# A change to a kernel

A Trainium2 kernel in raw Bass. Each change is traced through the code before it is run; then its result is given, and at the end why.

## The inputs

From the reference program:

~~~python
kernel_name = 'mk_decoder_preln_d4_seqx_r8_af9fd2'
~~~

The reference program's inputs, by name, type and shape:

~~~text
x: float32 [4, 256, 128]
ctx_768: float32 [4, 1601, 96]
mask_BxS_bf1: bool [4, 256]
mask_BxS2_bf1: bool [4, 1601]
L0_attn_Wq: float32 [128, 128]
L0_attn_Wk: float32 [128, 128]
L0_attn_Wv: float32 [128, 128]
L0_attn_Wo: float32 [128, 128]
L0_attn_ln_g: float32 [128]
L0_attn_ln_b: float32 [128]
L0_attn_head_scales: float32 [8]
L0_attn_head_dirs: float32 [8, 3]
L0_xattn_Wq: float32 [128, 1024]
L0_xattn_Wk: float32 [96, 1024]
L0_xattn_Wv: float32 [96, 1024]
L0_xattn_Wout: float32 [1024, 128]
L0_xattn_bout: float32 [128]
L0_ffn_w1: float32 [512, 128]
L0_ffn_b1: float32 [512]
L0_ffn_w2: float32 [128, 512]
L0_ffn_b2: float32 [128]
L1_attn_W_qkv: float32 [384, 128]
L1_attn_W_out: float32 [128, 128]
L1_xattn_Wq: float32 [128, 128]
L1_xattn_bq: float32 [128]
L1_xattn_Wk: float32 [96, 128]
L1_xattn_bk: float32 [128]
L1_xattn_Wv: float32 [96, 128]
L1_xattn_bv: float32 [128]
L1_xattn_Wo: float32 [128, 128]
L1_xattn_bo: float32 [128]
L1_ffn_gate_w: float32 [16, 128]
L1_ffn_w1: float32 [16, 128, 512]
L1_ffn_w2: float32 [16, 512, 128]
L2_attn_Wq1: float32 [128, 128]
L2_attn_Wq2: float32 [128, 128]
L2_attn_Wk1: float32 [128, 128]
L2_attn_Wk2: float32 [128, 128]
L2_attn_Wv: float32 [128, 256]
L2_attn_Wc: float32 [256, 128]
L2_attn_lq1: float32 [16, 8]
L2_attn_lk1: float32 [16, 8]
L2_attn_lq2: float32 [16, 8]
L2_attn_lk2: float32 [16, 8]
L2_xattn_Wq: float32 [128, 128]
L2_xattn_Wk: float32 [96, 128]
L2_xattn_Wv: float32 [96, 128]
L2_xattn_W_film_in: float32 [128, 256]
L2_xattn_b_film_in: float32 [256]
L2_xattn_W_film_out: float32 [128, 256]
L2_xattn_b_film_out: float32 [256]
L2_xattn_g_norm_in: float32 [128]
L2_xattn_b_norm_in: float32 [128]
L2_xattn_g_norm_out: float32 [128]
L2_xattn_b_norm_out: float32 [128]
L2_xattn_g_ffn: float32 [128]
L2_xattn_b_ffn: float32 [128]
L2_xattn_W1: float32 [128, 512]
L2_xattn_b1: float32 [512]
L2_xattn_W2: float32 [512, 128]
L2_xattn_b2: float32 [128]
L2_xattn_log_dt: float32 [128]
L2_xattn_A_re: float32 [128, 64]
L2_xattn_A_im: float32 [128, 64]
L2_xattn_C_re: float32 [128, 64]
L2_xattn_C_im: float32 [128, 64]
L2_xattn_D_skip: float32 [128]
L2_xattn_mod_gate: float32 []
L2_ffn_conv_w: float32 [128, 128, 3]
L2_ffn_conv_b: float32 [128]
L2_ffn_wqkv: float32 [384, 128]
L2_ffn_bqkv: float32 [384]
L2_ffn_wo: float32 [128, 128]
L2_ffn_bo: float32 [128]
L2_ffn_ln1_g: float32 [128]
L2_ffn_ln1_b: float32 [128]
L2_ffn_gate_w: float32 [128, 8]
L2_ffn_gate_b: float32 [8]
L2_ffn_w1: float32 [8, 128, 512]
L2_ffn_b1: float32 [8, 512]
L2_ffn_w2: float32 [8, 512, 128]
L2_ffn_b2: float32 [8, 128]
L2_ffn_ln2_g: float32 [128]
L2_ffn_ln2_b: float32 [128]
L3_attn_ln1_w: float32 [128]
L3_attn_ln1_b: float32 [128]
L3_attn_ln2_w: float32 [128]
L3_attn_ln2_b: float32 [128]
L3_attn_modr_w1: float32 [128, 32]
L3_attn_modr_b1: float32 [32]
L3_attn_modr_w2: float32 [32, 1]
L3_attn_modr_b2: float32 [1]
L3_attn_m_in_w: float32 [128, 512]
L3_attn_m_conv_w: float32 [256, 4]
L3_attn_m_conv_b: float32 [256]
L3_attn_m_xproj_w: float32 [256, 33]
L3_attn_m_out_w: float32 [256, 128]
L3_attn_moe_r_w: float32 [128, 8]
L3_attn_moe_r_b: float32 [8]
L3_attn_moe_w1: float32 [8, 128, 512]
L3_attn_moe_b1: float32 [8, 512]
L3_attn_moe_w2: float32 [8, 512, 128]
L3_attn_moe_b2: float32 [8, 128]
L3_xattn_W_d2v: float32 [128, 96]
L3_xattn_b_d2v: float32 [128]
L3_xattn_W_img: float32 [128, 128]
L3_xattn_b_img: float32 [128]
L3_xattn_W_txt: float32 [128, 128]
L3_xattn_b_txt: float32 [128]
L3_xattn_W_att0: float32 [64, 128]
L3_xattn_b_att0: float32 [64]
L3_xattn_W_att1: float32 [64, 128]
L3_xattn_b_att1: float32 [64]
L3_xattn_W_f1: float32 [512, 256]
L3_xattn_b_f1: float32 [512]
L3_xattn_W_f2: float32 [128, 512]
L3_xattn_b_f2: float32 [128]
L3_ffn_ln1_g: float32 [128]
L3_ffn_ln1_b: float32 [128]
L3_ffn_ln2_g: float32 [128]
L3_ffn_ln2_b: float32 [128]
L3_ffn_Wq: float32 [128, 128]
L3_ffn_bq: float32 [128]
L3_ffn_Wk: float32 [128, 128]
L3_ffn_bk: float32 [128]
L3_ffn_Wv: float32 [128, 128]
L3_ffn_bv: float32 [128]
L3_ffn_Wo: float32 [128, 128]
L3_ffn_bo: float32 [128]
L3_ffn_Wr: float32 [128, 8]
L3_ffn_br: float32 [8]
L3_ffn_e_w1: float32 [8, 128, 512]
L3_ffn_e_b1: float32 [8, 512]
L3_ffn_e_w2: float32 [8, 512, 128]
L3_ffn_e_b2: float32 [8, 128]
~~~

## The kernel

This version passes the check below. Parts that the changes do not touch are left out, as marked.

~~~python
from contextlib import ExitStack, contextmanager
import concourse.bass as bass
import numpy as np
from concourse import mybir
F32 = mybir.dt.float32
BF16 = mybir.dt.bfloat16
U8 = mybir.dt.uint8
I32 = mybir.dt.int32
ALU = mybir.AluOpType
ACT = mybir.ActivationFunctionType
X = mybir.AxisListType.X
RADD = bass.bass_isa.ReduceOp.add
RMAX = bass.bass_isa.ReduceOp.max
P = 128
B, S, C = 4, 256, 128
TILES = B * S // P
TPB = S // P
N = B * S
CTX, CD = 1601, 96
JT = (CTX + P - 1) // P
JLAST = CTX - (JT - 1) * P
# ... lines 22 to 27 left out
        self.nc, self.ctx, self.dram = nc, ctx, dram
# ... lines 29 to 50 left out
        self.ps = ctx.enter_context(nc.psum_tensor("banks", [P, 8, 512], F32))
    def sb(self, name, shape, dt=F32, ctx=None):
        return (ctx or self.ctx).enter_context(self.nc.sbuf_tensor(name, shape, dt))
# ... lines 54 to 73 left out
        self.engine, self.done, self.n = engine, done, 0
# ... lines 75 to 239 left out
def linear_columns(k, jobs, values=None, tiles=TILES, keys=None, beside=None):
# ... lines 241 to 312 left out
def self_attention(k, ctx_name, qT, kT, v, y, heads, dv, causal=True, beside=None):
# ... lines 314 to 325 left out
    with ExitStack() as ctx:
        low = k.sb(ctx_name + "_minus_max", [P, 2, 2, P], ctx=ctx)
        qs = k.sb(ctx_name + "_q_shifted", [P, 2, TPB * P], ctx=ctx)
        probs = k.sb(ctx_name + "_probs", [P, 2, 4, width], ctx=ctx)
        yT = k.sb(ctx_name + "_y_columns", [P, TILES, groups, P], ctx=ctx)
        rden = k.sb(ctx_name + "_reciprocal_sums", [P, TILES, heads], ctx=ctx)
        with k.stage() as (block, signal):
            scanned, reduced, turned, shifted, scored, exped, summed, copied, upright, recip, normed, cleared = (signal() for _ in range(12))
# ... lines 334 to 352 left out
            def _(pe):
# ... lines 354 to 402 left out
                def values(u):
                    b, g, segments = units[u]
                    pe.wait_ge(exped, exponentials * (u + 1))
                    for s, (it, at, count) in enumerate(segments):
                        for j in range(count):
                            for h in range(4):
                                mm = pe.matmul(k.ps[row(h), 4 + s, spare], v[:, b * TPB + j, 4 * g + h, :],
                                               probs[:, u % 2, h, at + j * P:at + (j + 1) * P], start=j == 0, stop=j == count - 1)
                    mm.then_inc(summed, 1)
# ... lines 412 to 430 left out
            def _(act):
                for u, (b, g, segments) in enumerate(units):
                    act.wait_ge(scored, u + 1)
                    if u >= 2:
                        act.wait_ge(summed, u - 1)
                    for bank, h in pairs:
                        act.activation(probs[:, u % 2, h:h + 2], k.ps[:, bank:bank + 2, 0:width], ACT.Exp).then_inc(exped, 1)
                    if not causal:
                        act.activation(probs[:, u % 2], k.ps[:, 4:8, 0:width], ACT.Exp).then_inc(exped, 1)
                    act.wait_ge(summed, u + 1)
                    first, n = b * TPB + segments[0][0], len(segments)
                    act.copy(yT[:, first:first + n, g, :], k.ps[:, 4:4 + n, spare]).then_inc(copied, 1)
# ... lines 443 to 447 left out
            def _(dve):
                dve.memset(low[:], 0.0).then_inc(cleared, 1)
# ... lines 450 to 474 left out
                for t in range(TILES):
                    dve.wait_ge(upright, t + 1)
                    o = k.ps[:, t, 0:BOTH].rearrange("p (h e) -> p h e", e=32)
                    dve.reciprocal(rden[:, t, :], o[:, :, dv]).then_inc(recip, 1)
                    dve.wait_ge(recip, t + 1)
                    dve.tensor_tensor(y[:, t], o[:, :, 0:dv], rden[:, t, :, None].broadcast_to([P, heads, dv]), ALU.mult).then_inc(normed, 1)
def attend_whole_batches(k, ctx_name, qT, kT, v, y, heads, dv):
# ... lines 482 to 484 left out
    with ExitStack() as ctx:
        low = k.sb(ctx_name + "_minus_max", [P, 2, TPB, P], ctx=ctx)
        qs = k.sb(ctx_name + "_q_shifted", [P, 2, S], ctx=ctx)
        probs = k.sb(ctx_name + "_probs", [P, 4, TPB * S], ctx=ctx)
        yT = k.sb(ctx_name + "_y_columns", [P, TILES, groups, P], ctx=ctx)
        rden = k.sb(ctx_name + "_reciprocal_sums", [P, TILES, heads], ctx=ctx)
        with k.stage() as (block, signal):
            scanned, reduced, turned, shifted, scored, exped, summed, copied, upright, recip, normed, cleared = (signal() for _ in range(12))
# ... lines 493 to 505 left out
            def _(pe):
# ... lines 507 to 528 left out
                def values(u):
                    b, g = units[u]
                    pe.wait_ge(exped, 2 * u + 2)
                    for j in range(TPB):
                        for h in range(4):
                            mm = pe.matmul(k.ps[row(h), 4, 0:S], v[:, b * TPB + j, 4 * g + h, :], probs[:, h, whole(j)],
                                           start=j == 0, stop=j == TPB - 1)
                    mm.then_inc(summed, 1)
# ... lines 537 to 552 left out
            def _(act):
                for u, (b, g) in enumerate(units):
                    act.wait_ge(scored, u + 1)
                    act.activation(probs[:, 2:4], k.ps[:, 6:8, :], ACT.Exp).then_inc(exped, 1)
                    act.activation(probs[:, 0:2], k.ps[:, 4:6, :], ACT.Exp).then_inc(exped, 1)
                    act.wait_ge(summed, u + 1)
                    act.copy(yT[:, b * TPB:(b + 1) * TPB, g, :], k.ps[:, 4, 0:S].rearrange("p (t j) -> p t j", t=TPB)).then_inc(copied, 1)
            @block.vector
            def _(dve):
                dve.memset(low[:], 0.0).then_inc(cleared, 1)
# ... lines 563 to 569 left out
                def shift(u):
# ... lines 571 to 573 left out
                    dve.tensor_tensor(qs[:, u % 2, :], queries(u), k.ps[:, 6, 0:S], ALU.add).then_inc(shifted, 1)
# ... lines 575 to 579 left out
                for t in range(TILES):
                    dve.wait_ge(upright, t + 1)
                    o = k.ps[:, t, 0:groups * P].rearrange("p (h e) -> p h e", e=32)
                    dve.reciprocal(rden[:, t, :], o[:, :, dv]).then_inc(recip, 1)
                    dve.wait_ge(recip, t + 1)
                    dve.tensor_tensor(y[:, t], o[:, :, 0:dv], rden[:, t, :, None].broadcast_to([P, heads, dv]), ALU.mult).then_inc(normed, 1)
# ... lines 586 to 602 left out
    return (pad_heads(np.tile(t, (1, 4)).astype(np.float32), d, 1).T for t in (cos, sin))
# ... lines 604 to 638 left out
    at, out = 0, {}
# ... lines 640 to 665 left out
        at = self.layers.index(layer) + 1
# ... lines 667 to 686 left out
def layer0_attention(k):
    H, d, G = 8, 16, 2
    with ExitStack() as ctx:
# ... lines 690 to 699 left out
        values = ValueRows(v, d)
# ... lines 701 to 719 left out
def rotated_columns(k, w, plain, q, kk, scale, values):
    G, HALF = plain.shape[1], 512
# ... lines 722 to 789 left out
def layer2_attention(k):
    H, d, G = 16, 8, 4
    LAMBDA = 0.8 - 0.6 * float(np.exp(-0.3))
    with ExitStack() as ctx:
# ... lines 794 to 799 left out
        values = ValueRows(v, 2 * d)
        normalise_columns(k, k.x, k.z, k.zT, values=values)
# ... lines 802 to 808 left out
        yT = k.sb("L2_yT", [P, 2, N], ctx=ctx)
# ... lines 810 to 812 left out
        with k.stage() as (block, signal):
# ... lines 814 to 824 left out
            def _(dve):
# ... lines 826 to 829 left out
                dve.tensor_reduce(ls[:, 0:2, :], lam[:, 0:2], X, ALU.add).then_inc(sums, 1)
# ... lines 831 to 918 left out
RING = 11
# ... lines 920 to 933 left out
def height(j):
    return min(P, ALL - j * P)
def attend_all_places(k, thirds, rows1, fold_q, fold_v, tail, bufs):
    ring, top, folded_top, greatest, q1, q_thirds, first, yT, gap, recip, over = bufs
    with k.stage() as (block, signal):
        scored, copied, shifted, exped, summed = (signal() for _ in range(5))
# ... lines 940 to 959 left out
        def _(pe):
# ... lines 961 to 985 left out
            def values(s):
                u, js = GROUP[s]
                bank = 4 + u % 2
                pe.wait_ge(exped, s + 1)
                if s == FIRST[u] and u >= 2:
                    pe.wait_ge(combined if u % 2 else evacuated, u // 2)
                for i, j in enumerate(js):
                    mm = pe.matmul(k.ps[0:CW, bank, :], rows1[0:height(j), j, :], ring[0:height(j), s % RING, i, :],
                                   start=s == FIRST[u] and i == 0, stop=s == LAST[u] and i == len(js) - 1)
                mm.then_inc(summed, 1)
# ... lines 996 to 1001 left out
            def mix(n):
                pe.wait_ge(divided, n + 1)
                for a in range(4):
                    mm = pe.matmul(k.ps[:, 7, a * P:(a + 1) * P], yT[0:CD + OVER, a * P:(a + 1) * P], fold_v[:, n // 2, :], start=True, stop=True)
                mm.then_inc(mixed, 1)
            query(0)
            for s in range(len(GROUP) + LAG + 3):
# ... lines 1009 to 1015 left out
                if 0 <= s - LAG - 1 < len(GROUP):
                    values(s - LAG - 1)
# ... lines 1018 to 1021 left out
        def _(act):
# ... lines 1023 to 1036 left out
            def take(s):
                js = GROUP[s][1]
                for p in range(2):
                    act.wait_ge(scored, 2 * s + p + 1)
                    if s >= RING:
                        act.wait_ge(summed, s - RING + 1)
                    pair = js[2 * p:2 * p + 2]
                    r = height(pair[-1])
                    bank = score_bank(s) + 2 * p
                    act.copy(ring[0:r, s % RING, 2 * p:2 * p + len(pair), :], k.ps[0:r, bank:bank + len(pair), :]).then_inc(copied, 1)
# ... lines 1047 to 1065 left out
        def _(dve):
# ... lines 1067 to 1073 left out
            def maximum(s, p):
                u, js = GROUP[s]
                i = s - FIRST[u]
                pair = js[2 * p:2 * p + 2]
                r, m = height(pair[-1]), len(pair)
# ... lines 1079 to 1111 left out
            def evacuate(n):
                dve.wait_ge(summed, LAST[2 * n] + 1)
# ... lines 1114 to 1117 left out
            def combine(n):
                dve.wait_ge(summed, LAST[2 * n + 1] + 1)
# ... lines 1120 to 1122 left out
                dve.tensor_tensor(yT[:], first[:], k.ps[0:CW, 5, :], ALU.add).then_inc(combined, 1)
# ... lines 1124 to 1170 left out
    H = 8
# ... lines 1172 to 1244 left out
def layer0_context(k):
    with k.ahead, ExitStack() as ctx:
# ... lines 1247 to 1249 left out
        bufs = (k.sb("L0x_ring", [P, RING, 4, 512], ctx=ctx), k.sb("L0x_maxima", [P, 2, 2, 512], ctx=ctx),
# ... lines 1251 to 1260 left out
        attend_all_places(k, a.thirds, a.rows1, a.fold_q, a.fold_v, a.tail, bufs)
# ... lines 1262 to 1269 left out
VW = 16
ITEMS = [(it, c, h) for it in range(TPB) for c in range(4) for h in range(4)]
BURSTS = [range(n, min(n + 3, len(ITEMS))) for n in range(0, len(ITEMS), 3)]
X_UNITS = [(b, g) for b in range(B) for g in range(4)]
TICKS = JT * len(X_UNITS)
NB = len(BURSTS)
SCAN_FROM, PART_AT, GATHER_AT, PREPARE_AT, ADD_AT, FLOOR_AT = -5, 6, 6, 7, 8, 9
PARTS_AHEAD = 4 * (B - 1)
KEY_PARTS = ((0, 401), (801, 400))
VALUE_PARTS = (range(0, 8), range(8, JT))
def bursts_in(n):
    u, i = divmod(n - SCAN_FROM, JT)
# ... lines 1282 to 1287 stand in the diff
    if i == FLOOR_AT and u + 1 < len(X_UNITS):
        out.append(("floor", u + 1))
    out += [("pair", p) for p, tiles in enumerate(PAIRS) if tiles[0] == n + 2]
    return out
X_SLOTS = [("values", 0), ("floor", 0), ("pair", 0)]
FIRST_SLOTS = len(X_SLOTS)
X_SLOTS += [slot for n in range(TICKS) for slot in slots_in(n)]
SLOT = {slot: n for n, slot in enumerate(X_SLOTS)}
class FirstKeys:
    def __init__(self, k, ctx, w, context, arrived, k_rows, kT):
        self.k, self.w, self.context, self.arrived, self.k_rows, self.kT = k, w, context, arrived, k_rows, kT
# ... lines 1299 to 1305 left out
    def place(self, act):
        act.wait_ge(self.projected, 1)
        act.activation(self.k_rows[:], self.k.ps[:, 3:7, :].rearrange("p a n -> p (a n)")[:, 0:CTX], ACT.Identity,
                       bias=self.w["bk"]).then_inc(self.placed, 1)
    def spread(self, sp, groups):
        d = 8
        sp.wait_ge(self.placed, 1)
        for g in groups:
            for h in range(4):
                sp.dma_start(self.kT[32 * h:32 * h + d, 0, g, :], self.k_rows[32 * g + d * h:32 * g + d * (h + 1), :]).then_inc(self.here[g], 16)
def attend_clipped(k, w, qT, context, c_sum, marks, limit, pick, y, arrived, first_keys, bufs):
    d, H, G = 8, 16, 4
    k_rows, kT, v, probs, floor, mx, nm, low, qs, yT, rden = bufs
    U = len(X_UNITS)
    with k.stage() as (block, signal):
# ... lines 1321 to 1326 stand in the diff
            return min(P, CTX - j * P)
        def scan_bank(m):
            return 3 if m < NB and m % 2 else 0
        @block.sync
        def _(sp):
            def spread(b):
                sp.wait_ge(part_taken, 4 * (b - 1) + 2)
                if b == 1:
                    sp.wait_ge(cleared, 4)
                for h in range(H):
                    sp.dma_start(kT[32 * (h % 4):32 * (h % 4) + d, b % 2, h // 4, :], k_rows[d * h:d * h + d, :]).then_inc(spread_keys, 16)
            def load(b):
                if b == 2:
                    sp.wait_ge(taken, SLOT[("values", 0)] + 1)
                else:
                    sp.wait_ge(part_taken, 4 * (b - 2))
# ... lines 1343 to 1351 left out
        def _(pe):
            def scan(m):
                u, burst = divmod(m, NB)
# ... lines 1355 to 1361 left out
                if burst == 0 and 2 <= u < PARTS_AHEAD + 2:
                    pe.wait_ge(part_taken, u - 1)
# ... lines 1364 to 1368 left out
                for i, item in enumerate(BURSTS[burst]):
                    it, c, h = ITEMS[item]
                    mm = pe.matmul(k.ps[:, bank + i, 0:WIDE], qT[row(h), g, b * S + it * P:b * S + (it + 1) * P],
                                   kT[row(h), b % 2, g, 400 * c:400 * c + WIDE], start=True, stop=True)
                mm.then_inc(scanned, 1)
            def turn(u):
                pe.wait_ge(clamped, u + 1)
                for it in range(TPB):
                    mm = pe.transpose(k.ps[:, 0, it * P:(it + 1) * P], low[:, u % 2, it, :], k.ident[:])
                mm.then_inc(turned, 1)
            def part_ahead(u):
# ... lines 1380 to 1387 left out
                else:
                    for i, j in enumerate(VALUE_PARTS[g - 2]):
                        mm = pe.matmul(k.ps[0:height(j), 1 + i // 4, i % 4 * P:(i % 4 + 1) * P],
                                       context[:, (b + 1) % 2, j * P:j * P + height(j)], w["v"], start=True, stop=True)
                mm.then_inc(part_made, 1)
            def fill(slot):
                kind, at = slot
                if SLOT[slot]:
                    pe.wait_ge(taken, SLOT[slot])
                if kind == "values":
                    for j in range(JT):
                        mm = pe.matmul(k.ps[0:height(j), 3 + j // 4, j % 4 * P:(j % 4 + 1) * P],
                                       context[:, at % 2, j * P:j * P + height(j)], w["v"], start=True, stop=True)
                elif kind == "floor":
                    pe.wait_ge(shifted, at + 1)
                    for h in range(4):
                        mm = pe.matmul(k.ps[:, 3 + h, 0:S], pick[row(h), :], qs[row(h), at % 2, :], start=True, stop=True)
                else:
                    for i, n in enumerate(PAIRS[at]):
                        u, j = divmod(n, JT)
                        b, g = X_UNITS[u]
                        for h in range(4):
                            mm = pe.matmul(k.ps[0:height(j), 3 + h, i * S:(i + 1) * S], kT[row(h), b % 2, g, j * P:j * P + height(j)],
                                           qs[row(h), u % 2, :], start=True, stop=True)
                mm.then_inc(filled, 1)
            def values(p):
                for i, n in enumerate(PAIRS[p]):
                    u, j = divmod(n, JT)
                    b, g = X_UNITS[u]
                    pe.wait_ge(clipped, n + 1)
                    if j == 0:
                        if b:
                            pe.wait_ge(part_taken, 4 * b)
                        else:
                            pe.wait_ge(taken, SLOT[("values", 0)] + 1)
                        if u:
# ... lines 1424 to 1430 stand in the diff
                scan(m)
            turn(0)
            early = [m for n in range(SCAN_FROM, 0) for m in bursts_in(n)]
            for i, slot in enumerate(X_SLOTS[0:FIRST_SLOTS]):
                fill(slot)
                scan(early[i])
            for m in early[FIRST_SLOTS:]:
                scan(m)
            for n in range(TICKS):
                u, i = divmod(n, JT)
                for m in bursts_in(n):
                    scan(m)
                if i == PREPARE_AT and u + 1 < U:
                    turn(u + 1)
                for slot in slots_in(n):
# ... lines 1446 to 1453 stand in the diff
                    mm = pe.transpose(k.ps[:, t, g * P:(g + 1) * P], yT[:, t, g, :], k.ident[:])
                mm.then_inc(upright, 1)
        @block.scalar
        def _(act):
            def take(slot):
                kind, at = slot
                act.wait_ge(filled, SLOT[slot] + 1)
                if kind == "values":
                    full = JT - 1
                    act.copy(v[:, 0, 0:full, :, 0:d], k.ps[:, 3:7, :].rearrange("p a (j h e) -> p (a j) h e", h=H, e=d)[:, 0:full])
                    act.copy(v[0:JLAST, 0, full, :, 0:d], k.ps[0:JLAST, 6, 0:P].rearrange("p (h e) -> p h e", h=H)).then_inc(taken, 1)
                elif kind == "floor":
                    if at >= 2:
                        act.wait_ge(clipped, JT * (at - 1))
# ... lines 1468 to 1476 stand in the diff
                b, g = X_UNITS[u]
                at = b + 1
                if g == 0:
                    for i in range(G):
                        act.wait_ge(first_keys.here[i], 64)
                    if b:
                        act.wait_ge(spread_keys, 16 * H * b)
                if g == 2:
                    if at == 1:
                        act.wait_ge(cleared, 4)
                    else:
                        act.wait_ge(summed, PAIR[JT * G * (at - 1) - 1] + 1)
                act.wait_ge(part_made, u + 1)
                if g < 2:
                    first, width = KEY_PARTS[g]
                    act.activation(k_rows[:, first:first + 2 * width].rearrange("p (a n) -> p a n", a=2), k.ps[:, 1:3, 0:width],
                                   ACT.Identity, bias=w["bk"]).then_inc(part_taken, 1)
                elif g == 2:
                    act.copy(v[:, at % 2, 0:8, :, 0:d], k.ps[:, 1:3, :].rearrange("p a (j h e) -> p (a j) h e", h=H, e=d)).then_inc(part_taken, 1)
                else:
                    act.copy(v[:, at % 2, 8:JT - 1, :, 0:d], k.ps[:, 1, :].rearrange("p (j h e) -> p j h e", h=H, e=d))
                    act.copy(v[0:JLAST, at % 2, JT - 1, :, 0:d], k.ps[0:JLAST, 2, 0:P].rearrange("p (h e) -> p h e", h=H)).then_inc(part_taken, 1)
            def copy(u):
                b, g = X_UNITS[u]
                act.wait_ge(summed, PAIR[JT * (u + 1) - 1] + 1)
                act.copy(yT[:, TPB * b:TPB * (b + 1), g, :], k.ps[:, 7, 0:S].rearrange("p (t j) -> p t j", t=TPB)).then_inc(copied, 1)
            for slot in X_SLOTS[0:FIRST_SLOTS]:
# ... lines 1504 to 1510 stand in the diff
                if i == PART_AT and u < PARTS_AHEAD:
                    take_part(u)
            copy(U - 1)
        @block.gpsimd
        def _(pool):
            pool.tensor_copy(kT[:, 1, 0:2].rearrange("p g n -> p (g n)"), k.row31[:].broadcast_to([P, 2 * CTX])).then_inc(cleared, 1)
            pool.tensor_copy(kT[:, 1, 2:4].rearrange("p g n -> p (g n)"), k.row31[:].broadcast_to([P, 2 * CTX])).then_inc(cleared, 1)
# ... lines 1518 to 1523 stand in the diff
                u, burst = divmod(m, NB)
                items = BURSTS[burst]
                dve.wait_ge(scanned, m + 1)
                dve.tensor_reduce(mx[:, u % 2, items[0]:items[-1] + 1], k.ps[:, scan_bank(m):scan_bank(m) + len(items), 0:WIDE], X, ALU.max).then_inc(reduced, 1)
            def prepare(u):
                dve.wait_ge(reduced, NB * (u + 1))
                dve.tensor_reduce(nm[:], mx[:, u % 2, :].rearrange("p (i c h) -> p i h c", i=TPB, c=4), X, ALU.max, negate=True).then_inc(gathered, 1)
# ... lines 1531 to 1533 left out
                dve.tensor_scalar(low[:, u % 2, :, 31::32], nm[:], -CLAMP, CLAMP, ALU.max, ALU.min).then_inc(clamped, 1)
            def add(u):
                b, g = X_UNITS[u]
                dve.wait_ge(turned, u + 1)
                if u >= 2:
                    dve.wait_ge(taken, SLOT[("pair", PAIR[JT * (u - 1) - 1])] + 1)
                dve.tensor_tensor(qs[:, u % 2, :].rearrange("p (t j) -> p t j", t=TPB),
                                  qT[:, g, b * S:(b + 1) * S].rearrange("p (t j) -> p t j", t=TPB), k.ps[:, 0, 0:S].rearrange("p (t j) -> p t j", t=TPB), ALU.add).then_inc(shifted, 1)
            def clip(n):
# ... lines 1543 to 1550 stand in the diff
            context_sum(0)
            for m in range(NB):
                reduce_(m)
            prepare(0)
            add(0)
            for n in range(SCAN_FROM, 0):
                for m in bursts_in(n):
                    reduce_(m)
            for n in range(TICKS):
                u, i = divmod(n, JT)
                if i == ADD_AT and u + 1 < U:
                    add(u + 1)
                clip(n)
                for m in bursts_in(n):
                    reduce_(m)
                if i == GATHER_AT and u + 1 < U:
                    prepare(u + 1)
                if i == PREPARE_AT and u % 4 == 2 and u // 4 + 1 < B:
                    context_sum(u // 4 + 1)
            for t in range(TILES):
                dve.wait_ge(upright, t + 1)
                o = k.ps[:, t, :].rearrange("p (h e) -> p h e", e=32)
                dve.reciprocal(rden[:, t, :], o[:, :, d]).then_inc(recip, 1)
                dve.wait_ge(recip, t + 1)
                dve.tensor_tensor(y[:, t], o[:, :, 0:d], rden[:, t, :, None].broadcast_to([P, H, d]), ALU.mult).then_inc(normed, 1)
def layer1_context(k):
    H, d, G = 16, 8, 4
    with ExitStack() as ctx:
# ... lines 1579 to 1586 left out
        mean = k.sb("L1x_value_mean", [P, B, H * d], ctx=ctx)
        U = len(PAIRS)
        marks = k.sb("L1x_marks", [P, U], ctx=ctx)
        nans = k.sb("L1x_nans", [P, U], ctx=ctx)
        flag = k.sb("L1x_flag", [P, 3], ctx=ctx)
        limit = k.sb("L1x_limit", [P, 1], ctx=ctx)
        bq = scaled(k, "L1x_scaled_bias", w["bq"], d ** -0.5, ctx)
# ... lines 1594 to 1600 stand in the diff
                k.sb("L1x_unit_maxima", [P, TPB, 4], ctx=ctx), low, k.sb("L1x_q_shifted", [P, 2, S], ctx=ctx),
                k.sb("L1x_y_columns", [P, TILES, G, P], ctx=ctx), k.sb("L1x_reciprocal", [P, TILES, H], ctx=ctx))
        with k.stage() as (block, signal):
            cleared = signal()
            @block.sync
            def _(sp):
                for b in range(2):
                    sp.dma_start(context[:, b, :], k.dram["context"][b]).then_inc(arrived[b], 16)
            @block.vector
            def _(dve):
                dve.memset(limit[:], -CLAMP)
                dve.memset(low[:], 0.0)
# ... lines 1613 to 1620 left out
            def _(act):
                act.copy(kT[:, 0].rearrange("p g n -> p (g n)"), k.row31[:].broadcast_to([P, G * CTX]))
        first_keys = FirstKeys(k, ctx, w, context, arrived, bufs[0], kT)
        normalise_columns(k, k.x, k.z, k.zT, keys=first_keys)
        linear_columns(k, [(qT[:, g, :], [(w["q"][:, g * P:(g + 1) * P], k.zT)], bq[:, g:g + 1], d ** -0.5, None) for g in range(G)], keys=first_keys)
        attend_clipped(k, w, qT, context, c_sum, marks, limit, pick, y, arrived, first_keys, bufs)
        with k.stage() as (block, signal):
# ... lines 1628 to 1637 left out
            def _(dve):
# ... lines 1639 to 1641 left out
                dve.tensor_reduce(flag[:, 0:1], nans[:], X, ALU.max).then_inc(counted, 1)
# ... lines 1643 to 1671 left out
def ternary_weights(k, layers):
    with k.stage() as (block, signal):
# ... lines 1674 to 1680 left out
        def _(dve):
            step = Steps(dve, own)
            for w, scale, _, _ in layers:
                dve.tensor_reduce(scale[:, 1:2], w, X, ALU.add, apply_absolute_value=True).then_inc(parts, 1)
# ... lines 1685 to 1709 left out
def quantise_rows(k, a, q, width, small, square, scale):
    with k.stage() as (block, signal):
# ... lines 1712 to 1720 left out
        def _(dve):
            step = Steps(dve, own)
            step(dve.tensor_reduce(small[:, 2, :], a[:], X, ALU.max, apply_absolute_value=True))
# ... lines 1724 to 1748 left out
def ternary_layers(k, w, qT, t1, t2, h, hq, small, square, s2):
    F = 4
    down = small[:, 4:8]
    with k.stage() as (block, signal):
# ... lines 1753 to 1790 left out
        def _(dve):
            step = Steps(dve, own)
            def magnitude(t):
                dve.wait_ge(active, t + 1)
                dve.tensor_reduce(down[:, 2, t:t + 1], h[:, t, :], X, ALU.max, apply_absolute_value=True).then_inc(greatest, 1)
# ... lines 1796 to 1834 left out
def elu_plus_one(k, a, low, own_rows, scale):
    first, second = a
    with k.stage() as (block, signal):
        lowered, exped, risen = signal(), signal(), signal()
        parts = [(t, g) for g in range(4) for t in (first, second)]
        @block.scalar
        def _(act):
            for n, (t, g) in enumerate(parts):
                act.wait_ge(lowered, n + 1)
                act.activation(low[:, n, :], low[:, n, :], ACT.Exp).then_inc(exped, 1)
        @block.vector
        def _(dve):
            for n, (t, g) in enumerate(parts):
                dve.tensor_scalar(low[:, n, :], t[:, g, :], 0.0, None, ALU.min).then_inc(lowered, 1)
            for n, (t, g) in enumerate(parts):
                dve.wait_ge(exped, n + 1)
                dve.scalar_tensor_tensor(out=t[:, g, :], in0=t[:, g, :], scalar=0.0, in1=low[:, n, :], op0=ALU.max, op1=ALU.add).then_inc(risen, 1)
# ... lines 1852 to 1854 left out
def linear_attention(k, qT, kT, v, y, blocks, heads, d, bufs):
    weights, yT, den, rden = bufs
# ... lines 1857 to 1860 left out
    with k.stage() as (block, signal):
        scored, masked, summed, copied, upright, floored, recip, normed = (signal() for _ in range(8))
# ... lines 1863 to 1865 left out
        def _(pe):
            def score(u):
# ... lines 1868 to 1871 left out
                for it, j, at in blocks_of:
                    for h in range(4):
                        mm = pe.matmul(k.ps[:, 4 * (u % 2) + h, at * P:(at + 1) * P], kT[row(h), g, b * S + j * P:b * S + (j + 1) * P],
                                       qT[row(h), g, b * S + it * P:b * S + (it + 1) * P], start=True, stop=True)
                mm.then_inc(scored, 1)
            def values(u):
                b, g = units[u]
                pe.wait_ge(masked, u + 1)
                for it, j, at in blocks_of:
                    for h in range(4):
                        mm = pe.matmul(k.ps[row(h), 4 * (u % 2) + it, spare], v[:, b * TPB + j, 4 * g + h, :],
                                       weights[:, u % 2, h, at * P:(at + 1) * P], start=j == 0, stop=j == it)
                mm.then_inc(summed, 1)
# ... lines 1885 to 1895 left out
        def _(act):
            for u, (b, g) in enumerate(units):
                act.wait_ge(summed, u + 1)
                act.copy(yT[:, b * TPB:(b + 1) * TPB, g, :], k.ps[:, 4 * (u % 2):4 * (u % 2) + TPB, spare]).then_inc(copied, 1)
        @block.vector
        def _(dve):
            for u, (b, g) in enumerate(units):
                dve.wait_ge(scored, u + 1)
                if u >= 2:
                    dve.wait_ge(summed, u - 1)
                dve.tensor_tensor(weights[:, u % 2], k.ps[:, 4 * (u % 2):4 * (u % 2) + 4, 0:3 * P],
                                  blocks[:, None, :].broadcast_to([P, 4, 3 * P]), ALU.mult).then_inc(masked, 1)
            for t in range(TILES):
# ... lines 1909 to 1912 left out
                dve.reciprocal(rden[:, t, :], den[:, t, :]).then_inc(recip, 1)
                dve.wait_ge(recip, t + 1)
                dve.tensor_tensor(y[:, t], o[:, :, 0:d], rden[:, t, :, None].broadcast_to([P, heads, d]), ALU.mult).then_inc(normed, 1)
def layer1_attention(k):
    H, d, G = 16, 8, 4
    with ExitStack() as ctx:
# ... lines 1919 to 1921 left out
        low = k.sb("L1a_low", [P, 2 * G, N], ctx=ctx)
# ... lines 1923 to 1925 left out
        bufs = (k.sb("L1a_weights", [P, 2, 4, 3 * P], ctx=ctx), k.sb("L1a_y_columns", [P, TILES, G, P], ctx=ctx),
# ... lines 1927 to 1934 left out
        values = ValueRows(v, d)
# ... lines 1936 to 2047 left out
        self.k, self.ctx = k, ExitStack()
# ... lines 2049 to 2079 left out
class ImageWork:
# ... lines 2081 to 2084 left out
        self.divided, self.rounded, self.product, self.taken = signal(), signal(), signal(), signal()
# ... lines 2086 to 2091 left out
    def combine(self, dve, q):
        dve.wait_ge(self.found, self.done["found"])
        dve.tensor_reduce(self.a.s[q][:, 1:2], self.a.greatest[:, q, :], X, ALU.max).then_inc(self.local, 1)
# ... lines 2095 to 2108 left out
    def multiply(self, pe, q, b, c, n):
        at, m = CHUNKS[c]
        if n >= 2:
            pe.wait_ge(self.taken, n - 1)
        weight = self.a.tern["img" if q else "d2v"]
        pe.matmul(self.a.k.ps[:, 6 + n % 2, 0:m], weight[:], self.a.part(q, b)[1][:, at:at + m], start=True, stop=True).then_inc(self.product, 1)
    def take(self, act, q, b, c, n):
        at, m = CHUNKS[c]
        act.wait_ge(self.product, n + 1)
        act.activation(self.a.big[:, b * CTX + at:b * CTX + at + m], self.a.k.ps[:, 6 + n % 2, 0:m], ACT.Identity,
                       bias=self.a.w["b_img" if q else "b_d2v"], scale=self.a.joint[:, q:q + 1],
                       accum_out=self.a.sums[:, b, c:c + 1] if q else None).then_inc(self.taken, 1)
# ... lines 2121 to 2125 left out
class ImageFirst(ImageWork):
# ... lines 2127 to 2153 left out
    def vector(self, dve):
# ... lines 2155 to 2190 left out
        for b in range(3):
            dve.wait_ge(self.taken, 4 * b + 4)
# ... lines 2193 to 2196 left out
        dve.wait_ge(self.taken, 16)
# ... lines 2198 to 2222 left out
class ImageLast(ImageWork):
# ... lines 2224 to 2240 left out
    def vector(self, dve):
# ... lines 2242 to 2246 left out
        dve.wait_ge(self.taken, 4)
# ... lines 2248 to 2291 left out
def layer1_ffn(k):
# ... lines 2293 to 2297 left out
    with ExitStack() as ctx:
        ew = ExpertWeights(k, "L1f", E, ctx)
        w = k.weights.use("L1_ffn")
        logits, onehot, probs, gates = (k.sb("L1f_" + n, [P, TILES, E], ctx=ctx) for n in ("logits", "onehot", "probs", "gates"))
# ... lines 2302 to 2330 left out
        with k.stage() as (block, signal):
# ... lines 2332 to 2334 left out
            def _(act):
                act.copy(zb[:, 0], k.z[:]).then_inc(cut, 1)
                act.wait_ge(exponents, 1)
                act.activation(probs[:], probs[:], ACT.Exp).then_inc(exped, 1)
# ... lines 2339 to 2355 left out
            def _(dve):
# ... lines 2357 to 2359 left out
                dve.tensor_tensor(probs[:], logits[:], best[:, :, None].broadcast_to(wide), ALU.subtract).then_inc(exponents, 1)
# ... lines 2361 to 2374 left out
def run_slots(k, E, capacity, PIECES, experts_ahead, bufs):
    ew, here = experts_ahead.w, experts_ahead.here
    numbers, own_slot, slot, gate, into, back, slot_row, xs, hT, ys, rest, zeros, zb = bufs
    with k.stage() as (block, signal):
        rowed, row_here, put, filled, taken, hidden, activated, product, kept, backed, own, gathered, cut = (signal() for _ in range(13))
# ... lines 2380 to 2385 left out
        def _(pe):
# ... lines 2387 to 2394 left out
            def first(e):
                pe.wait_ge(taken, pieces(e)[-1] + 1)
# ... lines 2397 to 2437 left out
        def _(act):
            def take(n):
                c, m = PIECES[n]
                act.wait_ge(filled, n + 1)
                act.copy(xs[:, c:c + m], k.ps[:, n, 0:m]).then_inc(taken, 1)
# ... lines 2443 to 2566 left out
def layer2_ffn(k):
    H, d, G, E = 16, 8, 4, 8
    k.image_ahead = image = ImageAhead(k)
    with ExitStack() as ctx:
# ... lines 2571 to 2577 left out
        with ExitStack() as inner:
# ... lines 2579 to 2605 left out
            values = ValueRows(v, d)
# ... lines 2607 to 2638 left out
def layer3_ffn(k):
    H, d, G, E = 16, 8, 4, 8
    with ExitStack() as ctx:
# ... lines 2642 to 2650 left out
        with ExitStack() as inner:
# ... lines 2652 to 2656 left out
            values = ValueRows(v, d)
# ... lines 2658 to 2692 left out
def layer3_attention(k):
# ... lines 2694 to 2697 left out
    with ExitStack() as ctx:
# ... lines 2699 to 2710 left out
        before = k.sb("L3a_before", [P, TPB, S], ctx=ctx)
        strict = k.sb("L3a_strictly_before", [P, P], ctx=ctx)
        rank, chosen, at = (k.sb("L3a_" + n, [P, TILES], ctx=ctx) for n in ("rank", "chosen", "position"))
# ... lines 2714 to 2719 left out
        gates, probs, hot = (k.sb("L3a_" + n, [P, B, E], ctx=ctx) for n in ("gates", "probs", "hot"))
# ... lines 2721 to 2752 left out
        with k.stage() as (block, signal):
# ... lines 2754 to 2778 left out
            def _(dve):
# ... lines 2780 to 2782 left out
                full = [P, B, S]
# ... lines 2784 to 2788 left out
                dve.tensor_tensor(s4, s4, best[:, 0, :, None].broadcast_to(full), ALU.subtract).then_inc(ready, 1)
# ... lines 2790 to 2822 left out
        with k.stage() as (block, signal):
            own, ready, exped = signal(), signal(), signal()
            full = [P, B, E]
# ... lines 2826 to 2829 left out
            def _(act):
                act.wait_ge(ready, 1)
                act.activation(probs[:], probs[:], ACT.Exp).then_inc(exped, 1)
# ... lines 2833 to 2919 left out
    at = {0: ("k", 0), 1: ("k", 2), 3: ("v", 0), 4: ("v", 2)}.get(i)
    return [(b + 1, at[0], at[1] + j) for j in range(2)] if at and b + 1 < B else []
PLACES_JOBS = [job for n in range(len(PLACES_UNITS)) for job in places_jobs(n)]
def best_places(k, w, ct, c_all, hidden, scaled, ea):
    H = PLACES_H
    units = PLACES_UNITS
    with ExitStack() as ctx:
        q = k.z[:].rearrange("p t n -> p (t n)")[:, None, :]
        qh = k.sb("L2x_q_of_head", [P, H, N], ctx=ctx)
        kT = k.sb("L2x_k", [P, 2, CTX], ctx=ctx)
# ... lines 2930 to 2958 left out
        with k.stage() as (block, signal):
            scored, copied, topped, exped, left, weighed, taken, recip, turned, moved, summed, stored = (signal() for _ in range(12))
            projected, placed = signal(), signal()
            def height(j):
                return min(P, CTX - j * P)
            @block.tensor
            def _(pe):
                def turn_and_sum(g):
                    pe.wait_ge(taken, H * (g + 1))
# ... lines 2968 to 2978 left out
                def add(g, i):
# ... lines 2980 to 2985 left out
                    mm.then_inc(summed, 1)
# ... lines 2987 to 3015 left out
            def _(act):
                def copy(n):
                    act.wait_ge(scored, n + 1)
                    if n >= 2:
                        act.wait_ge(topped, n - 1)
                        act.wait_ge(exped, n - 1)
                    act.copy(sc[:, n % 2, :], k.ps[:, 0:4, :].rearrange("p a n -> p (a n)")[:, 0:CTX]).then_inc(copied, 1)
                def place(job):
                    b, what, i = job
                    act.wait_ge(projected, PLACES_JOBS.index(job) + 1)
                    if what == "k":
                        c, m = CHUNKS[i]
                        act.copy(kT[:, b % 2, c:c + m], k.ps[:, 7, 0:m]).then_inc(placed, 1)
                    else:
                        if b >= 2:
                            act.wait_ge(summed, 4 * TPB * (b - 1))
                        m, r = (4, P) if i < 3 else (1, JLAST)
                        act.copy(v[0:r, b % 2, 4 * i:4 * i + m, :], k.ps[0:r, 7, 0:m * P].rearrange("p (j n) -> p j n", j=m)).then_inc(placed, 1)
                def move(g):
                    for i in range(4):
                        n = 4 * g + i
                        act.wait_ge(turned, n + 1)
                        if n >= 2:
                            act.wait_ge(summed, n - 1)
                        r, c = (P, 512) if i < 3 else (JLAST, P)
                        act.copy(pT[0:r, i % 2, 0:c], k.ps[0:r, 4 + i % 2, 0:c]).then_inc(moved, 1)
                def weigh(n):
                    act.wait_ge(left, n + 1)
                    act.wait_ge(recip, n + 1)
                    if n:
                        act.wait_ge(taken, n)
# ... lines 3047 to 3050 left out
                for n in range(len(units)):
# ... lines 3052 to 3057 left out
                    act.wait_ge(topped, n + 1)
# ... lines 3059 to 3069 left out
            def _(pool):
                for n, (b, it, h) in enumerate(units[:-1]):
# ... lines 3072 to 3075 left out
                    if n:
                        pool.wait_ge(taken, n)
# ... lines 3078 to 3164 left out
        at = [0]
# ... lines 3166 to 3239 left out
class SpectrumProducts:
# ... lines 3241 to 3244 left out
    def gpsimd(self, pool):
# ... lines 3246 to 3278 left out
        top, low = slice(0, 64), slice(64, P)
# ... lines 3280 to 3422 left out
def filter_long(k, w, spectrum, xin, z0, film, shift, xt):
    full = [P, B, P]
# ... lines 3425 to 3566 left out
def project_image(k, ints, attn, joint, biases, rows, keys, v):
    units = [(i, b) for i in range(2) for b in range(B)]
    with k.stage() as (block, signal):
        filled, kept, seen, taken = signal(), signal(), signal(), signal()
# ... lines 3571 to 3606 left out
def attend_image(k, halves, qT, keys, v, fused, bufs):
    d = 64
    q1, ring, big, folded_top, greatest, sums, rden, tmp = bufs
# ... lines 3610 to 3612 left out
    G = len(groups)
# ... lines 3614 to 3617 left out
    with k.stage() as (block, signal):
        asked, heard, scored, copied, maxed, half_folded, folded, placed = (signal() for _ in range(8))
        shifted, exped, summed, kept, upright, inverted, divided, fused_in = (signal() for _ in range(8))
# ... lines 3621 to 3768 left out
def layer3_context(k):
    a = k.image_ahead
    with a.ctx, ExitStack() as ctx:
# ... lines 3772 to 3774 left out
        with ExitStack() as inner:
# ... lines 3776 to 3779 left out
            bufs = (k.sb("L3x_q", [P, N], ctx=inner), k.sb("L3x_ring", [P, 2, JT, S], ctx=inner), a.big,
# ... lines 3781 to 3905 left out
~~~

## The check

Each version is built for the chip and then run in the instruction-level simulator with its race detector on. The run must end, and the outputs must be finite and agree with the reference within bounds. A version can fail by a data race, a semaphore race, a deadlock, NaN or inf, wrong values, a read of memory that it has not written, or a refusal by the build. The simulator fills memory that was never written with NaN and refuses most reads of bytes that still belong to an earlier tile. The race detector takes semaphore waits and drains, with what follows from them, as order. Queue order serves between TensorE's matmuls and transposes, except in the row-tile case below; on another engine it does not order a compute instruction's write after an earlier compute instruction's read, whatever the distance. It also counts as data races, when nothing orders them, two engines on one PSUM bank and 32-partition quadrant, reads included; two matmuls from different row tiles of one tiling mode into one bank and quadrant; and two Pool instructions in which different Q7 cores both read or both write the same 16 partitions, the cores being counted from each operand's start partition. A wait on an engine's compute instruction covers its earlier compute instructions. Most reads of SBUF or PSUM bytes last written under another tensor's name are refused, padding included.

## Change 1, to the kernel above

~~~diff
--- before.py
+++ after.py
@@ -1282,6 +1282,8 @@
     return [NB * (u + 1) + i] if i < NB and u + 1 < len(X_UNITS) else []
 PAIRS = [list(range(JT * u + j, JT * u + min(j + 2, JT))) for u in range(len(X_UNITS)) for j in range(0, JT, 2)]
 PAIR = {n: p for p, tiles in enumerate(PAIRS) for n in tiles}
+THREE = 3
+COPY_AT = 2
 def slots_in(n):
     u, i = divmod(n, JT)
     out = []
@@ -1321,6 +1323,7 @@
         scanned, reduced, gathered, clamped, turned, shifted = (signal() for _ in range(6))
         filled, taken, clipped, summed, copied, spread_keys, cleared = (signal() for _ in range(7))
         summed_context, upright, recip, normed, part_made, part_taken = (signal() for _ in range(6))
+        topped = signal()
         def row(h):
             return slice(32 * h, 32 * h + 32)
         def height(j):
@@ -1424,7 +1427,7 @@
                             pe.wait_ge(copied, u)
                     for h in range(4):
                         mm = pe.matmul(k.ps[32 * h:32 * h + VW, 7, 0:S], v[0:height(j), b % 2, j, 4 * g + h, :],
-                                       probs[0:height(j), p % 2, i, h * S:(h + 1) * S], start=j == 0, stop=j == JT - 1)
+                                       probs[0:height(j), p % THREE, i, h * S:(h + 1) * S], start=j == 0, stop=j == JT - 1)
                 mm.then_inc(summed, 1)
             pe.matmul(k.ps[:, 7, 0:S], low[:, 1, 0, :], low[:, 1].rearrange("p t n -> p (t n)"), start=True, stop=True)
             for m in range(NB):
@@ -1446,8 +1449,9 @@
                     fill(slot)
                 if i == PART_AT and u < PARTS_AHEAD:
                     part_ahead(u)
-                if n == PAIRS[PAIR[n]][-1]:
-                    values(PAIR[n])
+                if n == PAIRS[PAIR[n]][-1] and PAIR[n]:
+                    values(PAIR[n] - 1)
+            values(len(PAIRS) - 1)
             pe.wait_ge(copied, U)
             for t in range(TILES):
                 for g in range(G):
@@ -1468,9 +1472,9 @@
                     act.activation(floor[:, at % 2, :].rearrange("p (h q) -> p h q", h=4), k.ps[:, 3:7, 0:S], ACT.Exp, bias=limit[:]).then_inc(taken, 1)
                 else:
                     r, m = height(PAIRS[at][0] % JT), len(PAIRS[at])
-                    if at >= 2:
-                        act.wait_ge(summed, at - 1)
-                    act.activation(probs[0:r, at % 2, 0:m, :].rearrange("p a (h q) -> p h a q", h=4),
+                    if at >= THREE:
+                        act.wait_ge(summed, at - THREE + 1)
+                    act.activation(probs[0:r, at % THREE, 0:m, :].rearrange("p a (h q) -> p h a q", h=4),
                                    k.ps[0:r, 3:7, 0:m * S].rearrange("p h (a q) -> p h a q", a=m), ACT.Exp,
                                    accum_out=marks[0:r, at:at + 1]).then_inc(taken, 1)
             def take_part(u):
@@ -1504,7 +1508,7 @@
                 take(slot)
             for n in range(TICKS):
                 u, i = divmod(n, JT)
-                if i == 0 and u:
+                if i == COPY_AT and u:
                     copy(u - 1)
                 for slot in slots_in(n):
                     take(slot)
@@ -1518,6 +1522,12 @@
             pool.memset(v[:, 1], 0.0).then_inc(cleared, 1)
             pool.wait_ge(cleared, 3)
             pool.memset(v[:, 1, :, :, d:d + 1], 1.0).then_inc(cleared, 1)
+            for n in range(TICKS):
+                u, j = divmod(n, JT)
+                p = PAIR[n]
+                o = probs[0:height(j), p % THREE, n - PAIRS[p][0], :]
+                pool.wait_ge(topped, n + 1)
+                pool.tensor_tensor(o, o, floor[0:height(j), u % 2, :], ALU.max).then_inc(clipped, 1)
         @block.vector
         def _(dve):
             def reduce_(m):
@@ -1543,8 +1553,8 @@
                 u, j = divmod(n, JT)
                 p = PAIR[n]
                 dve.wait_ge(taken, SLOT[("pair", p)] + 1)
-                o = probs[0:height(j), p % 2, n - PAIRS[p][0], :]
-                dve.scalar_tensor_tensor(out=o, in0=o, scalar=1.0, in1=floor[0:height(j), u % 2, :], op0=ALU.min, op1=ALU.max).then_inc(clipped, 1)
+                o = probs[0:height(j), p % THREE, n - PAIRS[p][0], :]
+                dve.tensor_scalar(o, o, 1.0, None, ALU.min).then_inc(topped, 1)
             def context_sum(b):
                 dve.wait_ge(arrived[b], 16)
                 dve.tensor_reduce(c_sum[:, b:b + 1], context[:, b % 2, :], X, ALU.add).then_inc(summed_context, 1)
@@ -1594,7 +1604,7 @@
         v = k.sb("L1x_v", [P, 2, JT, H, VW], ctx=ctx)
         kT = k.sb("L1x_k", [P, 2, G, CTX], ctx=ctx)
         low = k.sb("L1x_minus_max", [P, 2, TPB, P], ctx=ctx)
-        probs = k.sb("L1x_probs", [P, 2, 2, 4 * S], ctx=ctx)
+        probs = k.sb("L1x_probs", [P, THREE, 2, 4 * S], ctx=ctx)
         mask = probs[:, 0, 0, :].bitcast(I32).rearrange("p (t n) -> p t n", t=TILES)
         bufs = (k.sb("L1x_k_rows", [P, CTX], ctx=ctx), kT, v, probs,
                 k.sb("L1x_floor", [P, 2, 4 * S], ctx=ctx), k.sb("L1x_maxima", [P, 2, len(ITEMS)], ctx=ctx),
~~~

### Trace

1. Hunks in order.
 - New constants `THREE = 3`, `COPY_AT = 2`, and a new signal `topped`.
 - PE `values` reads `probs` at `p % THREE`.
 - PE calls `values(PAIR[n] - 1)` at the last tick of pair PAIR[n], with `values(len(PAIRS) - 1)` after the loop.
 - Act's pair slot waits `summed >= at - 2` from at = 3 and writes `probs[..., at % THREE]`.
 - `copy(u - 1)` moves from i = 0 to i = 2, touching bank 7 and yT.
 - Pool gains 208 in-place max operations on `probs` with `floor`, waiting `topped` and incrementing `clipped`.
 - DVE `clip` becomes an in-place min that increments `topped`.
 - The `probs` allocation grows from 2 to 3 slots.

2. Numbers: JT = 13, JLAST = 65, 16 units, TICKS = 208. Each unit has 7 pairs (six doubles and one single), 112 in all. Unit u owns pairs 7u..7u+6. The slot of a pair is issued at its first tile minus 2: relative ticks -2, 0, 2, 4, 6, 8, 10. `ADD_AT` is 8 and `FLOOR_AT` is 9.

3. Does the ring of three protect PE's reads? Pair 3 writes slot 0 after `act.wait_ge(summed, 1)`, so after `values(0)`. Pair 50 waits 48, meaning pairs 0..47, and its slot 2 was last used by 47. Pair 111 waits 109, covering pair 108, also slot 0. `mm.then_inc(summed, 1)` stands outside the tile loop, so the count is per pair. `values` itself waited `clipped` for both tiles, so the Pool and DVE writes of the old pair are covered too.

4. The chain within one tile: Act exp increments `taken`; DVE waits `SLOT[("pair", p)] + 1`, applies min, increments `topped`; Pool waits `topped, n + 1`, applies max, increments `clipped`; PE waits `clipped, n + 1`. Every step between engines has a semaphore. The tile index `n - PAIRS[p][0]` is 0 or 1, and tile 12 uses 65 rows, which is the `r` that Act wrote. No unwritten row is touched.

5. Is Pool's read of `floor` ordered after Act's write? Floor 0 precedes pair 0 in `X_SLOTS`. Floor u+1 is issued at relative tick 9, pair 7(u+1) at tick 11. DVE's wait on the pair covers Act's earlier floor write, and `topped` carries it to Pool. In reverse, Act rewrites `floor[at % 2]` after `clipped >= 13(at-1)`: for at = 2 that is 13, all of unit 0. `clipped` now counts Pool reads, which are the reads concerned.

6. Could Pool complete out of count or clash between Q7 cores? The Trainium skill's GPSIMD page warns that consecutive Pool instructions are no barrier when another core's partitions are read. Here out, in0 and in1 all start at partition 0, as do the earlier Pool copies and memsets, so core k keeps the same 16 partitions throughout. Successive maxima touch different tiles, and a reused tile is reached only through PE, Act and DVE semaphores. Each core is in order, so `clipped` rises in order.

7. Operand legality: Pool reads and writes only SBUF float32, never PSUM. `tensor_tensor` with `ALU.max` is elementwise. `dve.tensor_scalar(o, o, 1.0, None, ALU.min)` has the form used in `elu_plus_one`. Min with 1 followed by max with floor is the former arithmetic.

8. Deadlock in the first trips. PE prelude fills values, floor 0 and pair 0; ticks 0 and 2 fill pairs 1 and 2. At tick 1 PAIR is 0, so nothing is summed. At tick 3 `values(0)` waits clipped 1 and 2, available from pair 0. At tick 4 `fill` of pair 3 waits pair 2's `taken`, which has no ring wait. Act then takes pair 3 with `summed >= 1`, already issued by PE.

9. A single-tile pair makes the distance shorter. Pair 7u+7 is filled at tick 13u+11, and that is also the last tick of pair 7u+5, where `values(7u+4)` follows the fill. Act's take of 7u+7 needs summed 7u+5, thus `values(7u+4)`. The fill itself needs only pair 7u+6 taken, which needs `values(7u+3)`, issued at 13u+9. PE passes the fill, then `values(7u+4)` needs clips through tile 13u+9, whose pair is taken long before. No cycle.

10. Moved copy. `copy(u-1)` at Act tick 13u+2 waits summed 7u, produced by `values(7u-1)` at PE tick 13u+1. For u = 1: `values(6)` at tick 14, copy at Act tick 15. `values(7)` is at PE tick 16 and waits `copied, 1`. Act's preceding slot, pair 8 at tick 13, waits summed 6, from `values(5)` at tick 12. PE's fill of pair 9 at tick 15 waits only pair 8 taken. Bank 7 is thus read before the `start` matmuls overwrite it. At the end `values(111)` waits clipped 208, the last copy waits summed 112, and PE then waits copied 16.

11. Does DVE block the loop? `clip(n)` waits `taken` only. `add(u+1)` at tick 8 waits the last pair of unit u-1, taken earlier. `take_part` for g = 2 waits summed 28b, reached about 28 ticks before, and so v is no longer read. In batch change, `values(28)` still waits part_taken 4, produced at tick 45. Scans may wait DVE's previous tick, whose pair needs only older sums.

12. Did the old DVE increments of `clipped` order anything else? The tail transposes write banks 0..7 after `values(111)` waited Pool's last increment, which followed DVE's `topped` 208. DVE's last reductions and its last add precede `clip(207)`, so the bank reads remain ordered transitively. The scan waits on lines 1355 to 1368 are left out.

13. Space: `probs` grows by 2*1024*4 = 8192 bytes per partition. The printed large ones are kT 51232, v 26624, probs 24576, yT 16384, k_rows 6404, floor 8192; with an assumed qT 16384 and context 12808 the stage is near 170 KB, against about 208 KiB. Resident weights are left out, so the total cannot be formed. `mask` still views slot 0, 1024 words.

14. Weighing: every ring, bank and floor reuse closes. The riskiest new access is Pool's in-place max, closed by `pool.wait_ge(topped, n + 1)` before it and `pe.wait_ge(clipped, n + 1)` after it. The remaining doubt is the unseen SBUF total. The forecast is a pass.

Verdict before the run: it passes the check (chance of passing: 84 in 100).

### Result

The version was refused by the build.

~~~text
AssertionError: tensor_tensor on nc.gpsimd: max with in0 dt.float32, in1 dt.float32 and out dt.float32 has no Pool-engine datapath: with a floating-point out the Pool engine runs only pow, or add, subtract and mult on floating-point inputs (neuron-cc: NCC_IBIR766 "the Pool engine only supports pow/add/subtract/mult for float TensorTensor", or NCC_IXCG966 / NCC_IXCG083 when in0 is a 32- or 64-bit integer); use nc.vector.tensor_tensor
  line 3895, in build_program: BUILD[layer](k)
  line 1636, in layer1_context: attend_clipped(k, w, qT, context, c_sum, marks, limit, pick, y, arrived, first_keys, bufs)
  line 1518, in attend_clipped: @block.gpsimd
  line 1530, in _: pool.tensor_tensor(o, o, floor[0:height(j), u % 2, :], ALU.max).then_inc(clipped, 1)
~~~

## Trying a fix

The message says that the Pool engine has no datapath for a float32 `tensor_tensor` with `max`: with a floating-point output it runs only pow, add, subtract and mult. The build stops at `pool.tensor_tensor(o, o, floor[...], ALU.max)`, added by change 1; step 7 wrongly accepted it as elementwise. A repair that keeps half of the clip on Pool must have no two-tensor maximum there. Exchanging the halves does so: the vector engine takes the maximum with `floor`, then Pool applies the scalar minimum 1.0. The printed clamp holds `nm` to at most `CLAMP`, and `limit` is `-CLAMP`, so `floor` is likely at most 1, given that `pick` selects that shift row; then min and max commute. Turning to arithmetic instead would need more passes. No other printed Pool line takes a maximum.

~~~diff
--- before.py
+++ after.py
@@ -1528,5 +1528,5 @@
                 o = probs[0:height(j), p % THREE, n - PAIRS[p][0], :]
                 pool.wait_ge(topped, n + 1)
-                pool.tensor_tensor(o, o, floor[0:height(j), u % 2, :], ALU.max).then_inc(clipped, 1)
+                pool.tensor_scalar(o, o, 1.0, None, ALU.min).then_inc(clipped, 1)
         @block.vector
         def _(dve):
@@ -1555,5 +1555,5 @@
                 dve.wait_ge(taken, SLOT[("pair", p)] + 1)
                 o = probs[0:height(j), p % THREE, n - PAIRS[p][0], :]
-                dve.tensor_scalar(o, o, 1.0, None, ALU.min).then_inc(topped, 1)
+                dve.tensor_tensor(o, o, floor[0:height(j), u % 2, :], ALU.max).then_inc(topped, 1)
             def context_sum(b):
                 dve.wait_ge(arrived[b], 16)
~~~

The refused operation leaves Pool, and no count changes. The vector engine's pair wait also covers the earlier floor write; `clipped` follows `topped`, so the scalar engine's floor rewrite still waits for the maximum. The main risk is that the build also limits a Pool `tensor_scalar` with `min`, which the message does not mention. The unseen SBUF total and a wait among the left-out lines remain as smaller risks. Chance of passing: 75 in 100.

The patched version passed the check.

The pass confirms that the build takes a Pool `tensor_scalar` with `min`, and that order, values and space hold in the check; nothing ran on a chip. It does not prove `floor` at most 1, a guess at left-out lines. "would need more passes" was not established. The patch cures the refusal but gives up the vector engine's one-tensor form: both `o` and `floor` are read there again.

## Why change 1 failed

The deciding rule stands in the message: for a floating-point output, Pool's two-tensor operations are a short list, and float32 is what `sb` gives by default. Before the change, `dve.scalar_tensor_tensor` did both halves of the clip on the Vector engine. The refusal comes when the instruction is emitted, before any question of order.

On a chip. The build refuses this version, so no program exists and nothing reaches a chip.

The trace in hindsight. Step 7 went wrong. It says "`tensor_tensor` with `ALU.max` is elementwise" and took that as proof that Pool runs it. It checked memory and dtype but did not ask which ALU operations Pool has for float32. The precedent from `elu_plus_one` covers only the Vector half of the split. The printed code showed the risk: apart from one wait, the Pool instructions printed in `attend_clipped` from before the change are `tensor_copy` and `memset`, so none vouched for a Pool `tensor_tensor` with max.

Step 11 says `summed` 28b is reached about 28 ticks before `take_part` needs it. `values(28b - 1)` is issued at tick 52b + 1 and the part is taken at tick 52b + 32, so the gap is 31. The conclusion is unaffected. Step 12 says that the scan waits on lines 1355 to 1368 are left out, but the one on lines 1362 and 1363, `pe.wait_ge(part_taken, u - 1)`, is printed.

The counts for the ring of three and the moved copy hold on recount, and the patched version keeps both. In step 5 the reads of `floor` are now the Vector engine's; `clipped` still covers them, since Pool waits on `topped` first. Step 14 left only the SBUF total open, so the operation did not enter the weighing; the pass settles that total.

To carry over. When a change puts a `tensor_tensor` with a floating-point output on Pool, check the ALU operation itself as well as memory and dtype: by the message, only pow, or add, subtract and mult on floating-point inputs, are accepted there.
